# A change to a kernel

A Trainium2 kernel in raw Bass. Each change is traced through the code before it is run; then its result is given, and at the end why.

## The inputs

From the reference program:

~~~python
kernel_name = 'mk_seq_postln_d2_jaxref_r8_1ee4e5'
~~~

The reference program's inputs, by name, type and shape:

~~~text
L0_attn_x: float32 [4, 1024, 128]
L0_attn_W0: float32 [256, 128]
L0_attn_b0: float32 [256]
L0_attn_W1: float32 [256, 128]
L0_attn_b1: float32 [256]
L0_ffn_wg: float32 [8, 128]
L0_ffn_w1: float32 [8, 256, 128]
L0_ffn_w3: float32 [8, 256, 128]
L0_ffn_w2: float32 [8, 128, 256]
L1_attn_Wq: float32 [128, 512]
L1_attn_Wk: float32 [128, 64]
L1_attn_Wv: float32 [128, 64]
L1_attn_Wo: float32 [256, 128]
L1_ffn_gate_w: float32 [8, 128]
L1_ffn_gate_b: float32 [8]
L1_ffn_w1: float32 [8, 128, 256]
L1_ffn_b1: float32 [8, 256]
L1_ffn_w2: float32 [8, 256, 128]
L1_ffn_b2: float32 [8, 128]
~~~

## The kernel

This version passes the check below. Parts that the changes do not touch are left out, as marked.

~~~python
from contextlib import ExitStack
import numpy as np
import concourse.bass as bass
from concourse import mybir
F32 = mybir.dt.float32
F32R = mybir.dt.float32r
ALU = mybir.AluOpType
ACT = mybir.ActivationFunctionType
AX = mybir.AxisListType
P = 128
BATCH = 4
SEQ = 1024
CH = 512
NC = SEQ // CH
NT = SEQ // P
TPC = CH // P
E = 8
HALF = 2
UNITS = NC * E * HALF
LAG = 4
NU, NB, NX = 4, 6, 8
NP = 3
QT = 2
NQ = NT // QT
PAIRS = 5
HEADS, KV, HD = 8, 2, 32
G = HEADS // KV
ROT = HD // 4
RH = ROT // 2
NH = HEADS + KV
QKV = HEADS * HD + 2 * KV * HD
# ... lines 32 to 40 stand in the diff
    return k // NT * (NT - 1) + k % NT
def unit(n):
    c, eh = divmod(n, E * HALF)
    return c, eh, slice(c * CH, (c + 1) * CH)
def woven(main, side, start, every, close=1):
    out, side, due = [], list(side), start
    for n, step in enumerate(main):
        out.append(step)
        if n >= due and side:
            out.append(side.pop(0))
# ... lines 51 to 74 stand in the diff
    out = [("stack", 0), ("stack", 1)] + turns[0] + [("stack", 2)] + turns[1] + [("stack", 3)]
    return out + woven(turns[2] + turns[3], maxima[:MU // 2], 0, 1) + maxima[MU // 2:] + [("row", 0)]
def attention_steps():
    out, m = [], MU
    for k in range(KV * NC * NT):
        gc, t = divmod(k, NT)
        for q in range(4):
            if q % 2 == 0:
                out.append(("scores", k, q // 2))
            elif k >= 1 and q == 1:
                out.append(("values", k - 1))
            elif k >= 1:
                out.append(("sum", k - 1))
            for _ in range((2, 1, 2, 1)[q]):
                if gc < KV * NC - 1 and m < MU * (gc + 2):
                    out.append(("max", m))
                    m += 1
        if gc < KV * NC - 1 and t == NT - 2:
            out.append(("row", gc + 1))
        if gc >= 1 and t < 4:
# ... lines 95 to 106 stand in the diff
    def sb(name, shape, dt=F32, at=None):
        size = int(np.prod(shape[1:])) * 4
# ... lines 109 to 115 left out
    with ctx:
# ... lines 117 to 119 left out
        ps = ctx.enter_context(nc.psum_tensor("ps", [P, 8, CH], F32))
        x_seq = sb("x_seq", [P, SEQ])
        gru_w = sb("gru_w", [P, 2, 2 * P])
        gru_b = sb("gru_b", [P, 2, 2])
        gru_hb = sb("gru_hb", [P, 2, 2])
        route_w = sb("route_w", [P, 2, E])
        route_b = sb("route_b", [P, E])
        up_w = [sb(f"up_w{i}", [P, 2, E * 2 * P], F32R) for i in range(2)]
# ... lines 128 to 130 left out
        down_b = sb("down_b", [2 * E, P])
        qkv_w = sb("qkv_w", [P, QKV])
        ogate_w = sb("ogate_w", [P, HEADS * HD])
        out_w = sb("out_w", [P, KV, P])
# ... lines 135 to 138 left out
        rank = sb("rank", [P, E])
# ... lines 140 to 142 left out
        xT = [sb(f"xT{i}", [P, SEQ]) for i in range(3)]
        xh0, xl0 = sb("xh0", [P, SEQ], F32R), sb("xl0", [P, SEQ], F32R)
        xh2, xl2 = sb("xh2", [P, SEQ], F32R), sb("xl2", [P, SEQ], F32R)
        xh, xl = {0: xh0, 2: xh2}, {0: xl0, 2: xl2}
        resid = sb("resid", [P, SEQ])
        x_tok = sb("x_tok", [P, NT, P])
        out_tok = sb("out_tok", [P, NT, P])
        g_r = sb("g_r", [P, CH], at=where["out_tok"])
# ... lines 151 to 154 left out
        r8 = [sb(f"r8_{i}", [P, NT, E]) for i in range(6)]
        r1 = [sb(f"r1_{i}", [P, NT]) for i in range(6)]
        wstack = sb("wstack", [P, NT, 2 * E], F32R)
        wT = [sb(f"wT{i}", [2 * E, SEQ], F32R) for i in range(2)]
        mpart = sb("mpart", [P, KV, G, NT, NC])
# ... lines 160 to 162 left out
        gT = sb("gT", [P, KV, SEQ])
        rden = sb("rden", [P, TPC, G])
        dsum = sb("dsum", [P, CH])
        val = sb("val", [P, NT, KV * HD])
        qk = sb("qk", [P, NT, NH * HD])
        g_a = sb("g_a", [P, CH], at=where["qk"])
        g_z = sb("g_z", [P, CH], at=where["qk"] + 4 * CH)
        g_s = sb("g_s", [P, CH], at=where["qk"] + 8 * CH)
        hid = sb("hid", [P, SEQ], at=where["qk"] + 12 * CH)
        kT = sb("kT", [3 * HD + 1, KV, SEQ], F32R)
        region = where["kT"]
        qT = sb("qT", [3 * HD + 1, KV * NC, G, CH], F32R)
# ... lines 175 to 183 left out
        e_hh = sb("e_hh", [P, NX, CH], F32R, at=region + 4 * CH * (1 + NU + NB))
        e_hl = sb("e_hl", [P, NX, CH], F32R, at=region + 4 * CH * (1 + NU + NB + NX))
# ... lines 186 to 196 stand in the diff
        names = [f"norm{i}_{x}" for i in range(4) for x in ("in", "turned", "var", "rstd", "done", "back")]
        names += [f"{x}{i}_made" for i in range(3) for x in ("xh", "xT", "xl")]
        names += [f"route{i}_{x}" for i in range(2) for x in ("mm", "logit", "exp", "weight", "turned", "wT")]
# ... lines 200 to 207 stand in the diff
        turn_sems = range(s[names[0]].num, s[names[-1]].num + 1)
        assert len(turn_sems) == len(names)
        raws = [("up0", up_w[0]), ("gate_up", gate_up_w), ("down0", down_w[0]),
                ("up1", up_w[1]), ("down1", down_w[1])]
        PAIR_ORDER = (PAIRS - 1,) + tuple(range(PAIRS - 1))
        def headT(pair, q):
# ... lines 214 to 224 stand in the diff
                return ordinal(m // MU) * MU + m % MU
            max_bank, before = {}, {}
# ... lines 227 to 244 left out
            with nc.Block() as block:
                @block.tensor
                def _(pe):
                    def mm3(to, w, k, xhi, xlo, start=True, stop=True):
                        cols = slice(k * P, (k + 1) * P)
                        pe.matmul(to, w[:, 0, cols], xhi, start=start, stop=False)
# ... lines 251 to 285 stand in the diff
                        pe.wait_ge(s[f"norm{i}_done"], c + 1)
# ... lines 287 to 308 stand in the diff
                        c, eh, tok = unit(n)
                        m = n // HALF
# ... lines 311 to 317 stand in the diff
                            pe.wait_ge(s[f"norm{1 + 2 * i}_in"], c)
# ... lines 319 to 333 stand in the diff
                            pe.wait_ge(s["pv_read"], KV * NC)
                        if n < UNITS:
                            c, eh, tok = unit(n)
                            if n % HALF == 0:
                                spread(0, n)
                            if n >= 2:
                                pe.wait_ge(s["mix0_h"], n - 1)
                            mm3(ps[:, 2 * (n % 2)], up_w[0], eh, xh0[:, tok], xl0[:, tok])
                            mm3(ps[:, 2 * (n % 2) + 1], gate_up_w, eh, xh0[:, tok], xl0[:, tok])\
                                .then_inc(s["mix0_mm"], 1)
# ... lines 344 to 385 stand in the diff
                            for t in range(QT):
                                mm = pe.transpose(ps[0:3 * HD, HEADB + n % 4, (j * QT + t) * P:(j * QT + t + 1) * P],
                                                  stack[:, q % 2, t, 2 * pair + j].bitcast(F32), ident[:])
                        mm.then_inc(s["heads_turned"], 1)
                    def max_(m):
                        g, j, t, c = max_unit(m)
                        n = max_ordinal(m)
                        if m == 0:
                            pe.wait_ge(s["headT_made"], NQ // NC * PAIRS)
                        if m == MU // NC:
                            pe.wait_ge(s["headT_made"], (NQ - 1) * PAIRS + 1)
                        if before[m]:
                            pe.wait_ge(s["max_red"], before[m])
                        if inverted[m]:
# ... lines 400 to 406 stand in the diff
                        pe.wait_ge(s["max_neg"], ordinal(gc) + 1)
                        pe.transpose(ps[0:G * TPC, MAXB, 0:P], mneg[:, gc], ident[:]).then_inc(s["mrow_turned"], 1)
                    def scores(k, p):
                        gc, t = divmod(k, NT)
                        if t == 0 and p == 0 and gc >= 1:
                            pe.wait_ge(s["mrow_placed"], 16 * (ordinal(gc) + 1))
                        for j in (2 * p, 2 * p + 1):
# ... lines 414 to 424 stand in the diff
                        for j in range(G):
                            mm = pe.matmul(ps[j * HD:(j + 1) * HD, OB], val[:, t, g * HD:(g + 1) * HD],
                                           prob[k % NP][:, j], start=t == 0, stop=t == NT - 1)
                        mm.then_inc(s["pv_mm"], 1)
# ... lines 429 to 439 left out
                    def invert(gc):
# ... lines 441 to 443 left out
                        mm.then_inc(s["den_turned"], 1)
                    def gated(gc):
                        pe.wait_ge(s["rden_made"], gc + 1)
                        for t in range(TPC):
                            for j in range(G):
                                mm = pe.matmul(ps[j * HD:(j + 1) * HD, DB[gc], t * P:(t + 1) * P],
# ... lines 450 to 460 stand in the diff
                               weights=weights, mix0=mix0, mix1=mix1, qkv=qkv, ogate=ogate, turn_heads=turn_heads,
                               max=max_, row=row, scores=scores, values=values, denominators=denominators,
                               invert=invert, gated=gated, project_out=project_out)
# ... lines 464 to 467 left out
                def _(act):
                    def split(n):
# ... lines 470 to 498 stand in the diff
                        if n >= NX:
                            act.wait_ge(s[f"mix{i}_down"], n - NX + 1)
                        act.activation(e_hh[:, n % NX], e_h[:, n % NB], ACT.Copy).then_inc(s[f"mix{i}_hi"], 1)
# ... lines 502 to 509 left out
                    def mix1(n):
                        if n == 0 and experts0:
                            act.wait_ge(s["mix0_down"], UNITS)
                        if n < UNITS:
                            eh = n % (E * HALF)
                            act.wait_ge(s["mix1_mm"], n + 1)
# ... lines 516 to 518 left out
                               .then_inc(s["mix1_act"], 1)
# ... lines 520 to 533 stand in the diff
                        act.wait_ge(s["rope_done"], q + 1)
                        if q >= 2:
                            act.wait_ge(s["heads_turned"], PAIRS * (q - 1))
                        x = qk[:, q * QT:(q + 1) * QT].rearrange("p t (h f) -> p t h f", f=HD)
                        act.activation(stack[:, q % 2, :, :, 0:HD], x, ACT.Copy).then_inc(s["stack_act"], 1)
# ... lines 539 to 567 left out
                def _(vec):
# ... lines 569 to 574 left out
                    def then(ins):
                        marked(ins)
                        last_marked()
                    def split(n):
                        vec.wait_ge(s["hi_made"], n + 1)
                        w = raws[n][1]
# ... lines 581 to 593 stand in the diff
                            marked(vec.scalar_tensor_tensor(g_s[:], g_s[:], 0.5, g_r[:], ALU.add, ALU.add))
# ... lines 595 to 602 left out
                        else:
# ... lines 604 to 606 left out
                            vec.scalar_tensor_tensor(to, to, 0.5, x_seq[:, c * CH:(c + 1) * CH], ALU.mult, ALU.add)\
# ... lines 608 to 614 stand in the diff
                            last = vec.bn_stats(stats[:, t], tile[t % TPC])
                        then(last)
                        for t in ts:
                            last = vec.bn_aggr(mv[:, t], stats[:, t])
                        then(last)
                        vec.tensor_scalar(var_eps[:, cs], mv[:, cs, 1], EPS, None, ALU.add)\
# ... lines 621 to 627 stand in the diff
                                                     ALU.subtract, ALU.mult)
                        last.then_inc(s[f"norm{i}_done"], 1)
                    def norm_back(i, c):
                        if i == 1:
# ... lines 632 to 656 stand in the diff
                            then(vec.tensor_tensor(eq, eq, ranks, ALU.mult))
# ... lines 658 to 664 stand in the diff
                            return
                        last_marked()
                        if part == 1:
                            first_of(pr, m1, oh1)
                        elif part == 2:
                            then(vec.scalar_tensor_tensor(ex, oh1, -2.0, pr, ALU.mult, ALU.add))
                            first_of(ex, m2, oh2)
                        elif part == 3:
                            then(vec.tensor_tensor(oh1, oh1, oh2, ALU.add))
                            marked(vec.tensor_tensor(pr, pr, oh1, ALU.mult))
                            if i == 0:
                                last_marked()
                                then(vec.tensor_tensor(sm, m1, m2, ALU.add))
                                then(vec.reciprocal(tmp, sm))
# ... lines 679 to 687 stand in the diff
                        if eh == E * HALF - 1:
                            if i == 0 and ("norm_turn", 2) in held:
                                vec.wait_ge(s["norm2_turned"], NC)
# ... lines 691 to 697 stand in the diff
                            vec.wait_ge(s["mix0_act"], n + 1)
# ... lines 699 to 701 left out
                            vec.tensor_tensor(e_h[:, n % NB], e_t[:], ps[:, 2 * (n % 2) + 1], ALU.mult)\
                               .then_inc(s["mix0_h"], 1)
# ... lines 704 to 706 left out
                    def mix1(n):
# ... lines 708 to 715 left out
                        if n >= LAG:
# ... lines 717 to 723 stand in the diff
                            vec.wait_ge(s["heads_turned"], PAIRS * (q - 1))
# ... lines 725 to 734 left out
                        vec.tensor_tensor(x2, x2c, x1s, ALU.add).then_inc(s["rope_done"], 1)
# ... lines 736 to 741 left out
                        vec.tensor_tensor(to[:, :, ks, 2 * HD:3 * HD], x[:, :, ks], hi[:, :, ks], ALU.subtract)\
                           .then_inc(s["stack_vec"], 1)
                    def max_(m):
                        g, j, t, c = max_unit(m)
                        vec.wait_ge(s["max_mm"], max_ordinal(m) + 1)
                        vec.tensor_reduce(mpart[:, g, j, t, c:c + 1], ps[:, max_bank[m]], AX.X, ALU.max)\
# ... lines 748 to 756 stand in the diff
                    def sum_(k):
# ... lines 758 to 765 left out
                        to = psum[1][:, 1]
# ... lines 767 to 773 stand in the diff
                    def invert(gc):
                        vec.wait_ge(s["den_turned"], gc + 1)
# ... lines 776 to 782 stand in the diff
                        vec.tensor_tensor(to, to, ps[:, DB[gc]], ALU.mult).then_inc(s["att_made"], 1)
# ... lines 784 to 790 stand in the diff
                               max=max_, row=row, sum=sum_, take_out=take_out, invert=invert,
                               gated=gated, project_out=project_out)
# ... lines 793 to 870 left out
        with nc.Block() as block:
# ... lines 872 to 890 left out
            def _(pool):
# ... lines 892 to 896 left out
                pool.affine_select(out=pick_f[:], in_=pick_f[:], compare_op=ALU.not_equal, fill=1.0,
                                   base=0, pattern=[[-1, E]], channel_multiplier=1).then_inc(const_made, 1)
# ... lines 899 to 916 stand in the diff
    split = lambda a: np.ascontiguousarray(a.astype(np.float32).reshape(NT, P, RH).transpose(1, 0, 2))
# ... lines 918 to 942 left out
def kernel(**inputs):
# ... lines 944 to 947 left out
    ins = {k: nc.dram_tensor(f"in_{k}", v.shape, mybir.dt.from_np(v.dtype), kind="ExternalInput").ap()
# ... lines 949 to 953 left out
~~~

## The check

Each version is built for the chip and then run in the instruction-level simulator with its race detector on. The run must end, and the outputs must be finite and agree with the reference within bounds. A version can fail by a data race, a semaphore race, a deadlock, NaN or inf, wrong values, a read of memory that it has not written, or a refusal by the build. The simulator fills memory that was never written with NaN and refuses most reads of bytes that still belong to an earlier tile.

## Change 1, to the kernel above

~~~diff
--- before.py
+++ after.py
@@ -32,9 +32,13 @@
 MU = G * TPC * NC
 EPS = 1e-5
 SCALE = float(HD) ** -0.5
+PROJ_OPS = TPC + KV
+def group_and_chunk(gc):
+    c, g = divmod(gc, KV)
+    return g, c
 def max_unit(m):
     gc, u = divmod(m, MU)
-    g, qc = divmod(gc, NC)
+    g, qc = group_and_chunk(gc)
     c, jt = divmod(u, G * TPC)
     return g, jt // TPC, qc * TPC + jt % TPC, c
 def summed(k):
@@ -51,24 +55,22 @@
             goes_on = side and side[0][0] in ("state", "choose") and side[0][-1] > 0
             due = n + (close if goes_on else every)
     return out + side
-def recurrence_steps():
+def recurrence_steps(c):
     out = []
-    for k in range(2 * NC):
-        out += [("gate", k), ("hidden", k)] + [("state", k, part) for part in range(4 + k // NC)]
-    return out + [("next_x",)] + norm_steps(0) + route_steps(0)
-def norm_steps(i):
-    out = []
-    for c in range(NC):
-        out += [("norm_turn", i, c), ("norm_apply", i, c)] + [("norm_back", i, c)] * (i < 3)
-    return out
-def route_steps(i):
-    return [("logits", i)] + [("choose", i, part) for part in range(5)] + [("weights", i, c) for c in range(NC)]
+    for k in (2 * c, 2 * c + 1):
+        out += [("gate", k), ("hidden", k)] + [("state", k, part) for part in range(4 + k % 2)]
+    return out + [("next_x",)] * (c == NC - 1) + norm_steps(0, c) + route_steps(0, c)
+def norm_steps(i, c):
+    return [("norm_turn", i, c), ("norm_apply", i, c)] + [("norm_back", i, c)] * (i < 3)
+def route_steps(i, c):
+    return [("logits", i, c)] + [("choose", i, c, part) for part in range(5)] + [("weights", i, c)]
 def first_expert_steps():
     return [("mix0", n) for n in range(UNITS + LAG)]
 def second_expert_steps():
     return [("mix1", n) for n in range(UNITS + LAG)]
-def project_steps():
-    return norm_steps(1) + [("qkv", t) for t in range(NT)] + [("ogate", k) for k in range(KV * NC)]
+def project_steps(c):
+    return norm_steps(1, c) + [("qkv", t) for t in range(c * TPC, (c + 1) * TPC)] \
+        + [("ogate", g, c) for g in range(KV)]
 def head_steps():
     turns = [[("turn_heads", q, n) for n in range(PAIRS)] for q in range(NQ)]
     maxima = [("max", m) for m in range(MU)]
@@ -95,12 +97,13 @@
             out.append((("take_out", "denominators", "invert", "gated")[t], gc - 1))
     last = KV * NC - 1
     return out + [("values", KV * NC * NT - 1), ("sum", KV * NC * NT - 1), ("take_out", last)]
-def join_steps():
+def last_part_steps():
     last = KV * NC - 1
-    return [("denominators", last), ("invert", last), ("gated", last)] + [("project_out", c) for c in range(NC)] \
-        + norm_steps(2) + route_steps(1)
+    return [(name, last) for name in ("denominators", "invert", "gated")]
+def join_steps(c):
+    return [("project_out", c)] + norm_steps(2, c) + route_steps(1, c)
 def last_norm_steps():
-    return norm_steps(3) + [("store", c) for c in range(NC)]
+    return norm_steps(3, 0) + norm_steps(3, 1) + [("store", c) for c in range(NC)]
 def build_network(nc, d, out):
     ctx = ExitStack()
     place = [nc.sbuf_base]
@@ -186,11 +189,7 @@
         assert max(ends) <= nc.sbuf_usable_end, (max(ends), nc.sbuf_usable_end)
         RNN, MAXB, OB, SB0 = 4, 0, 2, 5
         DB = (3,) * (KV * NC - 1) + (7,)
-        NORM_TURN = {0: 4, 1: 7, 2: 7, 3: 7}
-        NORM_BACK = {0: 4, 1: 3, 2: 7}
-        ROUTE = {0: 4, 1: 7}
-        SPREAD, DOWN, OUTB = 4, 6, 7
-        PROJ = (3, 7)
+        SPREAD, DOWN = 4, 6
         HEADB = 2
         const_made, vec_const = sem("const_made"), sem("vec_const")
         small_in, raw_in = sem("small_in"), [sem(f"raw_in{n}") for n in range(5)]
@@ -200,8 +199,8 @@
         names += [f"mix{i}_{x}" for i in range(2) for x in ("mm", "act", "h", "hi", "lo", "down")]
         names += """gate_mm gate_made hidden_mm hidden_made gru_state gru_sum vec_step
             hi_made lo_made
-            qkv_mm qkv_read rope_done stack_act stack_vec heads_turned headT_made
-            ogate_mm ogate_done max_mm max_red max_neg mrow_turned mrow_made mrow_placed
+            proj_mm proj_read rope_done stack_act stack_vec heads_turned headT_made
+            max_mm max_red max_neg mrow_turned mrow_made mrow_placed
             score_mm prob_made pv_mm pv_read pair_summed third_summed fourth_summed den_mm den_read den_turned rden_made
             rden_mm att_made wo_mm out_stored next_in ones_row""".split()
         s = {n: sem(n) for n in names}
@@ -214,11 +213,25 @@
             if pair < G * KV // 2:
                 g, j = divmod(2 * pair, G)
                 c, half = divmod(q, 2)
-                return qT[0:3 * HD, g * NC + c, j:j + 2, half * QT * P:(half + 1) * QT * P]
+                return qT[0:3 * HD, c * KV + g, j:j + 2, half * QT * P:(half + 1) * QT * P]
             return kT[0:3 * HD, :, q * QT * P:(q + 1) * QT * P]
         def turn(steps, b=None, nxt=None):
             held = set(x for st in steps for x in (st[0], st[:2]))
             attention, experts0, experts1 = "scores" in held, "mix0" in held, "mix1" in held
+            first, final = not attention, not experts0
+            x_of = {0: xT[0], 1: xT[1], 2: xT[0 if final else 2]}
+            xh_of, xl_of = ({0: a[0], 2: a[0 if final else 2]} for a in (xh, xl))
+            wT_of = (wT[0], wT[0 if final else 1])
+            def bank(what, c):
+                if what in ("gate", "norm0", "back0", "route0"):
+                    return 7 if first else RNN
+                if what in ("out", "norm2", "back2", "route1"):
+                    return (4, 3)[c] if final else 7
+                return 3 if what == "back1" and not (first and c == 0) else 7
+            def proj_bank(n):
+                return 7 if first and n < PROJ_OPS else (3, 7)[n % 2]
+            def proj_ordinal(t):
+                return t // TPC * PROJ_OPS + t % TPC
             def ordinal(gc):
                 return gc - 1 if gc else (KV * NC - 1 if attention else 0)
             def max_ordinal(m):
@@ -251,35 +264,39 @@
                         pe.matmul(to, w[:, 1, cols], xhi, start=False, stop=False)
                         return pe.matmul(to, w[:, 0, cols], xlo, start=False, stop=stop)
                     def gate(k):
-                        layer, c = divmod(k, NC)
+                        c, layer = divmod(k, 2)
                         if k == 0 and not attention:
                             pe.wait_ge(small_in, SMALL)
                             pe.wait_ge(const_made, 4)
                             pe.wait_ge(vec_const, 3)
                         if k >= 1:
                             pe.wait_ge(s["gru_state"], k)
+                        if layer == 0 and c >= 1:
+                            pe.wait_ge(s["route0_wT"], c)
                         x = (x_seq if layer == 0 else hid)[:, c * CH:(c + 1) * CH]
-                        pe.matmul(ps[:, RNN], gru_w[:, layer, 0:P], x, start=True, stop=True)\
+                        pe.matmul(ps[:, bank("gate", 0)], gru_w[:, layer, 0:P], x, start=True, stop=True)\
                           .then_inc(s["gate_mm"], 1)
                     def hidden(k):
-                        layer, c = divmod(k, NC)
+                        c, layer = divmod(k, 2)
                         pe.wait_ge(s["gate_made"], k + 1)
                         x = (x_seq if layer == 0 else hid)[:, c * CH:(c + 1) * CH]
-                        pe.matmul(ps[:, RNN], gru_w[:, layer, P:2 * P], x, start=True, stop=True)\
+                        pe.matmul(ps[:, bank("gate", 0)], gru_w[:, layer, P:2 * P], x, start=True, stop=True)\
                           .then_inc(s["hidden_mm"], 1)
                     def norm_turn(i, c):
-                        pe.wait_ge(s[f"norm{i}_in"], NC if i in (0, 2) else c + 1)
+                        pe.wait_ge(s[f"norm{i}_in"], c + 1)
                         if c >= 1:
                             pe.wait_ge(s[f"norm{i}_done"], c)
-                            if i in (0, 2):
-                                pe.wait_ge(s[f"xT{i}_made"], c)
+                            if i == 1:
+                                pe.wait_ge(s["proj_read"], c * PROJ_OPS)
                         elif i == 1 and experts1:
                             pe.wait_ge(s["route1_wT"], NC)
+                        elif i == 1:
+                            pe.wait_ge(s["route0_wT"], NC)
                         elif i == 3 and "ogate" in held:
-                            pe.wait_ge(s["ogate_done"], KV * NC)
+                            pe.wait_ge(s["proj_read"], NC * PROJ_OPS)
                         for t in range(TPC):
                             tok = (c * TPC + t) * P
-                            mm = pe.transpose(ps[:, NORM_TURN[i], t * P:(t + 1) * P],
+                            mm = pe.transpose(ps[:, bank(f"norm{i}", c), t * P:(t + 1) * P],
                                               resid[:, tok:tok + P], ident[:])
                         mm.then_inc(s[f"norm{i}_turned"], 1)
                     def norm_back(i, c):
@@ -287,22 +304,19 @@
                         if c >= 1:
                             pe.wait_ge(s[f"xT{i}_made"], c)
                         for t in range(TPC):
-                            mm = pe.transpose(ps[:, NORM_BACK[i], t * P:(t + 1) * P],
+                            mm = pe.transpose(ps[:, bank(f"back{i}", c), t * P:(t + 1) * P],
                                               x_tok[:, c * TPC + t], ident[:])
                         mm.then_inc(s[f"norm{i}_back"], 1)
-                    def logits(i):
-                        x = xT[2 * i]
-                        pe.wait_ge(s[f"xT{2 * i}_made"], NC)
-                        for t in range(NT):
-                            mm = pe.matmul(ps[:, ROUTE[i], t * E:(t + 1) * E], x[:, t * P:(t + 1) * P],
-                                           route_w[:, i], start=True, stop=True)
+                    def logits(i, c):
+                        pe.wait_ge(s[f"xT{2 * i}_made"], c + 1)
+                        for t in range(c * TPC, (c + 1) * TPC):
+                            mm = pe.matmul(ps[:, bank(f"route{i}", c), t * E:(t + 1) * E],
+                                           x_of[2 * i][:, t * P:(t + 1) * P], route_w[:, i], start=True, stop=True)
                         mm.then_inc(s[f"route{i}_mm"], 1)
                     def weights(i, c):
-                        pe.wait_ge(s[f"route{i}_weight"], 1)
-                        if c >= 1:
-                            pe.wait_ge(s[f"route{i}_wT"], c)
+                        pe.wait_ge(s[f"route{i}_weight"], c + 1)
                         for t in range(TPC):
-                            mm = pe.transpose(ps[0:2 * E, ROUTE[i], t * P:(t + 1) * P],
+                            mm = pe.transpose(ps[0:2 * E, bank(f"route{i}", c), t * P:(t + 1) * P],
                                               wstack[:, c * TPC + t].bitcast(F32), ident[:])
                         mm.then_inc(s[f"route{i}_turned"], 1)
                     def spread(i, n):
@@ -311,7 +325,7 @@
                         if m >= 2:
                             pe.wait_ge(s[f"mix{i}_h"], 2 * (m - 1))
                         pe.matmul(ps[:, SPREAD + m % 2], pick[:, eh // HALF:eh // HALF + 1].broadcast_to([2 * E, P]),
-                                  wT[i][:, tok], start=True, stop=True)
+                                  wT_of[i][:, tok], start=True, stop=True)
                     def down(i, n):
                         c, eh, tok = unit(n)
                         if eh == 0 and c >= 1:
@@ -319,15 +333,16 @@
                         if eh == 0 and i == 1:
                             if c == 0 and experts0:
                                 pe.wait_ge(s["norm1_in"], NC)
-                            pe.matmul(ps[:, DOWN], down_b[:], wT[1][:, tok].bitcast(F32), start=True, stop=False)
+                            pe.matmul(ps[:, DOWN], down_b[:], wT_of[1][:, tok].bitcast(F32), start=True, stop=False)
                         pe.wait_ge(s[f"mix{i}_hi"], n + 1)
                         pe.wait_ge(s[f"mix{i}_lo"], n + 1)
                         mm3(ps[:, DOWN], down_w[i], eh, e_hh[:, n % NX], e_hl[:, n % NX],
                             start=i == 0 and eh == 0, stop=eh == E * HALF - 1).then_inc(s[f"mix{i}_down"], 1)
                     def mix0(n):
+                        if n < UNITS and n % (E * HALF) == 0:
+                            pe.wait_ge(s["route0_wT"], unit(n)[0] + 1)
+                            pe.wait_ge(s["xl0_made"], unit(n)[0] + 1)
                         if n == 0:
-                            pe.wait_ge(s["route0_wT"], NC)
-                            pe.wait_ge(s["xl0_made"], NC)
                             if not attention:
                                 pe.wait_ge(s["lo_made"], len(raws))
                         if n == 1 and attention:
@@ -344,42 +359,41 @@
                         if n >= LAG:
                             down(0, n - LAG)
                     def mix1(n):
-                        if n == 0:
-                            pe.wait_ge(s["route1_wT"], NC)
-                            pe.wait_ge(s["xl2_made"], NC)
-                            if experts0:
-                                pe.wait_ge(s["mix0_h"], UNITS)
+                        if n < UNITS and n % (E * HALF) == 0:
+                            pe.wait_ge(s["route1_wT"], unit(n)[0] + 1)
+                            pe.wait_ge(s["xl2_made"], unit(n)[0] + 1)
+                        if n == 0 and experts0:
+                            pe.wait_ge(s["mix0_h"], UNITS)
+                        if n == 2 and final:
+                            pe.wait_ge(s["pv_read"], KV * NC)
                         if n < UNITS:
                             c, eh, tok = unit(n)
                             if n % HALF == 0:
                                 spread(1, n)
                             if n >= 3:
                                 pe.wait_ge(s["mix1_act"], n - 2)
-                            mm3(ps[:, n % 3], up_w[1], eh, xh2[:, tok], xl2[:, tok]).then_inc(s["mix1_mm"], 1)
+                            mm3(ps[:, n % 3], up_w[1], eh, xh_of[2][:, tok], xl_of[2][:, tok]).then_inc(s["mix1_mm"], 1)
                         if n >= LAG:
                             down(1, n - LAG)
                     def qkv(t):
-                        if t == 0:
-                            pe.wait_ge(s["xT1_made"], NC)
-                        if t >= 2:
-                            pe.wait_ge(s["qkv_read"], t - 1)
-                        pe.matmul(ps[:, PROJ[t % 2], 0:QKV], xT[1][:, t * P:(t + 1) * P], qkv_w[:],
-                                  start=True, stop=True).then_inc(s["qkv_mm"], 1)
-                    def ogate(k):
-                        g, c = divmod(k, NC)
-                        if k < 2:
-                            pe.wait_ge(s["qkv_read"], NT - 1 + k)
-                        else:
-                            pe.wait_ge(s["ogate_done"], k - 1)
-                        pe.matmul(ps[:, PROJ[k % 2]], ogate_w[:, g * P:(g + 1) * P],
-                                  xT[1][:, c * CH:(c + 1) * CH], start=True, stop=True).then_inc(s["ogate_mm"], 1)
+                        n = proj_ordinal(t)
+                        if t % TPC == 0:
+                            pe.wait_ge(s["xT1_made"], t // TPC + 1)
+                        project(n, ps[:, proj_bank(n), 0:QKV], xT[1][:, t * P:(t + 1) * P], qkv_w[:])
+                    def project(n, to, lhsT, rhs):
+                        if n % PROJ_OPS:
+                            pe.wait_ge(s["proj_read"], n if proj_bank(n - 1) == proj_bank(n) else n - 1)
+                        pe.matmul(to, lhsT, rhs, start=True, stop=True).then_inc(s["proj_mm"], 1)
+                    def ogate(g, c):
+                        n = c * PROJ_OPS + TPC + g
+                        project(n, ps[:, proj_bank(n)], ogate_w[:, g * P:(g + 1) * P], xT[1][:, c * CH:(c + 1) * CH])
                     def turn_heads(q, turned):
                         n, pair = q * PAIRS + turned, PAIR_ORDER[turned]
                         if turned == 0:
                             pe.wait_ge(s["stack_act"], 2 * (q + 1))
                             pe.wait_ge(s["stack_vec"], q + 1)
                         if n == 0:
-                            pe.wait_ge(s["ogate_done"], KV * NC)
+                            pe.wait_ge(s["proj_read"], NC * PROJ_OPS)
                         if n >= 4:
                             pe.wait_ge(s["headT_made"], n - 3)
                         for j in range(2):
@@ -400,7 +414,7 @@
                             pe.wait_ge(s["att_made"], inverted[m])
                         if m % MU == 0 and ordinal(m // MU) >= 1:
                             pe.wait_ge(s["mrow_made"], ordinal(m // MU))
-                        pe.matmul(ps[:, max_bank[m]], qT[0:3 * HD, g * NC + t // TPC, j, t % TPC * P:(t % TPC + 1) * P],
+                        pe.matmul(ps[:, max_bank[m]], qT[0:3 * HD, m // MU, j, t % TPC * P:(t % TPC + 1) * P],
                                   kT[0:3 * HD, g, c * CH:(c + 1) * CH], start=True, stop=True)\
                           .then_inc(s["max_mm"], 1)
                     def row(gc):
@@ -414,11 +428,11 @@
                             n = k * G + j
                             if n >= 3:
                                 pe.wait_ge(s["prob_made"], n - 2)
-                            pe.matmul(ps[:, SB0 + n % 3], kT[:, gc // NC, t * P:(t + 1) * P], qT[:, gc, j],
+                            pe.matmul(ps[:, SB0 + n % 3], kT[:, group_and_chunk(gc)[0], t * P:(t + 1) * P], qT[:, gc, j],
                                       start=True, stop=True).then_inc(s["score_mm"], 1)
                     def values(k):
                         gc, t = divmod(k, NT)
-                        g = gc // NC
+                        g = group_and_chunk(gc)[0]
                         pe.wait_ge(s["prob_made"], G * (k + 1))
                         if t == 0 and gc >= 1:
                             pe.wait_ge(s["pv_read"], gc)
@@ -450,11 +464,11 @@
                                                rden[:, t, j:j + 1].broadcast_to([P, HD]), ident[:], start=True, stop=True)
                         mm.then_inc(s["rden_mm"], 1)
                     def project_out(c):
-                        pe.wait_ge(s["att_made"], KV * NC)
+                        pe.wait_ge(s["att_made"], KV * (c + 1))
                         if c >= 1:
-                            pe.wait_ge(s["norm2_in"], c)
+                            pe.wait_ge(s["route1_wT"], c)
                         for g in range(KV):
-                            mm = pe.matmul(ps[:, OUTB], out_w[:, g], gT[:, g, c * CH:(c + 1) * CH],
+                            mm = pe.matmul(ps[:, bank("out", c)], out_w[:, g], gT[:, g, c * CH:(c + 1) * CH],
                                            start=g == 0, stop=g == KV - 1)
                         mm.then_inc(s["wo_mm"], 1)
                     own = dict(gate=gate, hidden=hidden, norm_turn=norm_turn, norm_back=norm_back, logits=logits,
@@ -470,29 +484,29 @@
                         act.wait_ge(raw_in[n], 16)
                         act.activation(raws[n][1][:, 0], raw[:, n], ACT.Copy).then_inc(s["hi_made"], 1)
                     def gate(k):
-                        layer = k // NC
+                        layer = k % 2
                         act.wait_ge(s["gate_mm"], k + 1)
-                        act.activation(g_z[:], ps[:, RNN], ACT.Tanh, scale=0.5, bias=gru_hb[:, layer, 0:1])\
+                        act.activation(g_z[:], ps[:, bank("gate", 0)], ACT.Tanh, scale=0.5, bias=gru_hb[:, layer, 0:1])\
                            .then_inc(s["gate_made"], 1)
                     def hidden(k):
-                        layer = k // NC
+                        layer = k % 2
                         act.wait_ge(s["hidden_mm"], k + 1)
-                        act.activation(g_s[:], ps[:, RNN], ACT.Tanh, scale=0.5, bias=gru_hb[:, layer, 1:2])\
+                        act.activation(g_s[:], ps[:, bank("gate", 0)], ACT.Tanh, scale=0.5, bias=gru_hb[:, layer, 1:2])\
                            .then_inc(s["hidden_made"], 1)
                     def norm_back(i, c):
                         tok = slice(c * CH, (c + 1) * CH)
                         act.wait_ge(s[f"norm{i}_back"], c + 1)
                         if i != 1:
-                            act.activation(xh[i][:, tok], ps[:, NORM_BACK[i]], ACT.Copy).then_inc(s[f"xh{i}_made"], 1)
-                        act.activation(xT[i][:, tok], ps[:, NORM_BACK[i]], ACT.Copy).then_inc(s[f"xT{i}_made"], 1)
-                    def choose(i, part):
-                        if part > 0:
-                            return
-                        act.wait_ge(s[f"route{i}_logit"], 1)
-                        act.activation(r8[1][:], r8[0][:], ACT.Exp).then_inc(s[f"route{i}_exp"], 1)
+                            act.activation(xh_of[i][:, tok], ps[:, bank(f"back{i}", c)], ACT.Copy).then_inc(s[f"xh{i}_made"], 1)
+                        act.activation(x_of[i][:, tok], ps[:, bank(f"back{i}", c)], ACT.Copy).then_inc(s[f"xT{i}_made"], 1)
+                    def choose(i, c, part):
+                        if part == 0:
+                            ts = slice(c * TPC, (c + 1) * TPC)
+                            act.wait_ge(s[f"route{i}_logit"], c + 1)
+                            act.activation(r8[1][:, ts], r8[0][:, ts], ACT.Exp).then_inc(s[f"route{i}_exp"], 1)
                     def weights(i, c):
                         act.wait_ge(s[f"route{i}_turned"], c + 1)
-                        act.activation(wT[i][:, c * CH:(c + 1) * CH], ps[0:2 * E, ROUTE[i]], ACT.Copy)\
+                        act.activation(wT_of[i][:, c * CH:(c + 1) * CH], ps[0:2 * E, bank(f"route{i}", c)], ACT.Copy)\
                            .then_inc(s[f"route{i}_wT"], 1)
                     def hi(i, n):
                         act.wait_ge(s[f"mix{i}_h"], n + 1)
@@ -520,14 +534,16 @@
                         if 1 <= n <= UNITS:
                             hi(1, n - 1)
                     def qkv(t):
-                        act.wait_ge(s["qkv_mm"], t + 1)
-                        act.activation(qk[:, t], ps[:, PROJ[t % 2], 0:NH * HD], ACT.Copy)
-                        act.activation(val[:, t], ps[:, PROJ[t % 2], NH * HD:QKV], ACT.Copy).then_inc(s["qkv_read"], 1)
-                    def ogate(k):
-                        g, c = divmod(k, NC)
-                        act.wait_ge(s["ogate_mm"], k + 1)
-                        act.activation(gT[:, g, c * CH:(c + 1) * CH], ps[:, PROJ[k % 2]], ACT.Silu)\
-                           .then_inc(s["ogate_done"], 1)
+                        n = proj_ordinal(t)
+                        act.wait_ge(s["proj_mm"], n + 1)
+                        act.activation(qk[:, t], ps[:, proj_bank(n), 0:NH * HD], ACT.Copy)
+                        act.activation(val[:, t], ps[:, proj_bank(n), NH * HD:QKV], ACT.Copy)\
+                           .then_inc(s["proj_read"], 1)
+                    def ogate(g, c):
+                        n = c * PROJ_OPS + TPC + g
+                        act.wait_ge(s["proj_mm"], n + 1)
+                        act.activation(gT[:, g, c * CH:(c + 1) * CH], ps[:, proj_bank(n)], ACT.Silu)\
+                           .then_inc(s["proj_read"], 1)
                     def stack_(q):
                         if q == 0:
                             act.wait_ge(s["mix1_down" if experts1 else "mix0_down"], UNITS)
@@ -581,13 +597,13 @@
                         vec.tensor_tensor(w[:, 1], raw[:, n], w[:, 0].bitcast(F32), ALU.subtract)\
                            .then_inc(s["lo_made"], 1)
                     def state(k, part):
-                        layer, c = divmod(k, NC)
+                        c, layer = divmod(k, 2)
                         to = (hid if layer == 0 else resid)[:, c * CH:(c + 1) * CH]
                         if part == 0:
                             vec.wait_ge(s["gate_made"], k + 1)
                             vec.tensor_scalar(g_a[:], g_z[:], -0.5, 0.5, ALU.mult, ALU.add)
                             vec.wait_ge(s["hidden_made"], k + 1)
-                            vec.tensor_scalar(g_r[:], ps[:, RNN], gru_b[:, layer, 1:2], 0.0, ALU.add, ALU.max)
+                            vec.tensor_scalar(g_r[:], ps[:, bank("gate", 0)], gru_b[:, layer, 1:2], 0.0, ALU.add, ALU.max)
                             marked(vec.tensor_scalar(g_s[:], g_s[:], 0.0, 0.5, ALU.min, ALU.mult))
                         elif part == 1:
                             last_marked()
@@ -608,7 +624,7 @@
                                .then_inc(s["norm0_in"], 1)
                     def norm_turn(i, c):
                         vec.wait_ge(s[f"norm{i}_turned"], c + 1)
-                        tile = [ps[:, NORM_TURN[i], t * P:(t + 1) * P] for t in range(TPC)]
+                        tile = [ps[:, bank(f"norm{i}", c), t * P:(t + 1) * P] for t in range(TPC)]
                         ts = range(TPC * c, TPC * (c + 1))
                         cs = slice(TPC * c, TPC * (c + 1))
                         for t in ts:
@@ -621,7 +637,7 @@
                            .then_inc(s[f"norm{i}_var"], 1)
                     def norm_apply(i, c):
                         vec.wait_ge(s[f"norm{i}_rstd"], c + 1)
-                        tile = [ps[:, NORM_TURN[i], t * P:(t + 1) * P] for t in range(TPC)]
+                        tile = [ps[:, bank(f"norm{i}", c), t * P:(t + 1) * P] for t in range(TPC)]
                         to = out_tok if i == 3 else x_tok
                         for t in range(TPC * c, TPC * (c + 1)):
                             last = vec.tensor_scalar(to[:, t], tile[t % TPC], mv[:, t, 0:1], rstd[:, t:t + 1],
@@ -632,25 +648,27 @@
                             return
                         tok = slice(c * CH, (c + 1) * CH)
                         vec.wait_ge(s[f"xT{i}_made"], c + 1)
-                        vec.tensor_tensor(xl[i][:, tok], xT[i][:, tok], xh[i][:, tok].bitcast(F32), ALU.subtract)\
+                        vec.tensor_tensor(xl_of[i][:, tok], x_of[i][:, tok], xh_of[i][:, tok].bitcast(F32), ALU.subtract)\
                            .then_inc(s[f"xl{i}_made"], 1)
                     def over(x):
-                        return x.rearrange("p (t e) -> p t e", e=1).broadcast_to([P, NT, E])
-                    def logits(i):
-                        lg, pr, mx = r8[0][:], r8[2][:], r1[0][:]
-                        vec.wait_ge(s[f"route{i}_mm"], 1)
-                        got = ps[:, ROUTE[i], 0:NT * E].rearrange("p (t e) -> p t e", e=E)
+                        return x.rearrange("p (t e) -> p t e", e=1).broadcast_to([P, TPC, E])
+                    def logits(i, c):
+                        ts = slice(c * TPC, (c + 1) * TPC)
+                        lg, pr, mx = r8[0][:, ts], r8[2][:, ts], r1[0][:, ts]
+                        vec.wait_ge(s[f"route{i}_mm"], c + 1)
+                        got = ps[:, bank(f"route{i}", c), c * TPC * E:(c + 1) * TPC * E].rearrange("p (t e) -> p t e", e=E)
                         if i == 0:
                             then(vec.tensor_copy(pr, got))
                         else:
-                            bias = route_b[:].rearrange("p (t e) -> p t e", t=1).broadcast_to([P, NT, E])
+                            bias = route_b[:].rearrange("p (t e) -> p t e", t=1).broadcast_to([P, TPC, E])
                             then(vec.tensor_tensor(pr, got, bias, ALU.add))
                         then(vec.tensor_reduce(mx, pr, AX.X, ALU.max))
                         vec.tensor_tensor(lg, pr, over(mx), ALU.subtract).then_inc(s[f"route{i}_logit"], 1)
-                    def choose(i, part):
-                        ex, pr, eq, oh1, oh2 = (r[:] for r in r8[1:])
-                        sm, m1, v, m2, tmp = (r[:] for r in r1[1:])
-                        ranks = rank[:].rearrange("p (t e) -> p t e", t=1).broadcast_to([P, NT, E])
+                    def choose(i, c, part):
+                        ts = slice(c * TPC, (c + 1) * TPC)
+                        ex, pr, eq, oh1, oh2 = (r[:, ts] for r in r8[1:])
+                        sm, m1, v, m2, tmp = (r[:, ts] for r in r1[1:])
+                        ranks = rank[:].rearrange("p (t e) -> p t e", t=1).broadcast_to([P, TPC, E])
                         def first_of(x, m, oh):
                             then(vec.tensor_reduce(m, x, AX.X, ALU.max))
                             then(vec.tensor_tensor(eq, x, over(m), ALU.is_equal))
@@ -658,7 +676,7 @@
                             then(vec.tensor_reduce(v, eq, AX.X, ALU.max))
                             marked(vec.tensor_tensor(oh, eq, over(v), ALU.is_equal))
                         if part == 0:
-                            vec.wait_ge(s[f"route{i}_exp"], 1)
+                            vec.wait_ge(s[f"route{i}_exp"], c + 1)
                             then(vec.tensor_reduce(sm, ex, AX.X, ALU.add))
                             then(vec.reciprocal(tmp, sm))
                             marked(vec.tensor_tensor(pr, ex, over(tmp), ALU.mult))
@@ -679,9 +697,9 @@
                                 marked(vec.tensor_tensor(pr, pr, over(tmp), ALU.mult))
                         else:
                             if i == 1 and ("logits", 0) in held:
-                                vec.wait_ge(s["route0_turned"], NC)
-                            then(vec.tensor_copy(wstack[:, :, 0:E], pr))
-                            vec.tensor_tensor(wstack[:, :, E:2 * E], pr, wstack[:, :, 0:E].bitcast(F32),
+                                vec.wait_ge(s["route0_turned"], c + 1)
+                            then(vec.tensor_copy(wstack[:, ts, 0:E], pr))
+                            vec.tensor_tensor(wstack[:, ts, E:2 * E], pr, wstack[:, ts, 0:E].bitcast(F32),
                                               ALU.subtract).then_inc(s[f"route{i}_weight"], 1)
                     def add_down(i, n):
                         c, eh, tok = unit(n)
@@ -691,7 +709,7 @@
                             if i == 1 and ("norm_turn", 1) in held:
                                 vec.wait_ge(s["norm1_turned"], NC)
                             vec.wait_ge(s[f"mix{i}_down"], n + 1)
-                            vec.tensor_tensor(resid[:, tok], xT[2 * i][:, tok], ps[:, DOWN], ALU.add)\
+                            vec.tensor_tensor(resid[:, tok], x_of[2 * i][:, tok], ps[:, DOWN], ALU.add)\
                                .then_inc(s[f"norm{1 + 2 * i}_in"], 1)
                     def mix0(n):
                         if n < UNITS:
@@ -717,7 +735,7 @@
                             add_down(1, n - LAG)
                     def stack_(q):
                         cs = slice(q * QT, (q + 1) * QT)
-                        vec.wait_ge(s["qkv_read"], QT * (q + 1))
+                        vec.wait_ge(s["proj_read"], proj_ordinal(QT * (q + 1) - 1) + 1)
                         if q == 0:
                             vec.wait_ge(s["mix1_down" if experts1 else "mix0_down"], UNITS)
                         if q >= 2:
@@ -748,9 +766,10 @@
                            .then_inc(s["max_red"], 1)
                     def row(gc):
                         n = ordinal(gc)
+                        g, c = group_and_chunk(gc)
                         vec.wait_ge(s["max_red"], (n + 1) * MU)
                         vec.tensor_reduce(mneg[:, gc].rearrange("p (j t) -> p j t", j=G),
-                                          mpart[:, gc // NC, :, gc % NC * TPC:(gc % NC + 1) * TPC],
+                                          mpart[:, g, :, c * TPC:(c + 1) * TPC],
                                           AX.X, ALU.max, negate=True).then_inc(s["max_neg"], 1)
                         vec.wait_ge(s["mrow_turned"], n + 1)
                         vec.tensor_copy(mrow[:, gc], ps[0:G * TPC, MAXB, 0:P]).then_inc(s["mrow_made"], 1)
@@ -767,7 +786,7 @@
                         vec.tensor_tensor(to, to if t >= 2 else prob[(k - 1) % NP][:, 3], prob[k % NP][:, 3], ALU.add)\
                            .then_inc(s["fourth_summed"], 1)
                     def take_out(gc):
-                        g, c = divmod(gc, NC)
+                        g, c = group_and_chunk(gc)
                         to = gT[:, g, c * CH:(c + 1) * CH]
                         vec.wait_ge(s["pv_mm"], NT * (gc + 1))
                         vec.tensor_tensor(to, to, ps[:, OB], ALU.mult).then_inc(s["pv_read"], 1)
@@ -776,7 +795,7 @@
                         one_of_head = ps[:, DB[gc]].rearrange("p (t j f) -> p t j f", t=TPC, j=G)[:, :, :, 0]
                         vec.reciprocal(rden[:], one_of_head).then_inc(s["rden_made"], 1)
                     def gated(gc):
-                        g, c = divmod(gc, NC)
+                        g, c = group_and_chunk(gc)
                         to = gT[:, g, c * CH:(c + 1) * CH]
                         vec.wait_ge(s["rden_mm"], gc + 1)
                         vec.wait_ge(s["pv_read"], gc + 1)
@@ -784,7 +803,7 @@
                     def project_out(c):
                         tok = slice(c * CH, (c + 1) * CH)
                         vec.wait_ge(s["wo_mm"], c + 1)
-                        vec.tensor_tensor(resid[:, tok], xT[1][:, tok], ps[:, OUTB], ALU.add)\
+                        vec.tensor_tensor(resid[:, tok], xT[1][:, tok], ps[:, bank("out", c)], ALU.add)\
                            .then_inc(s["norm2_in"], 1)
                     own = dict(split=split, state=state, norm_turn=norm_turn, norm_apply=norm_apply,
                                norm_back=norm_back, logits=logits, choose=choose, mix0=mix0, mix1=mix1, stack=stack_,
@@ -899,18 +918,27 @@
                 pool.wait_ge(const_made, 3)
                 pool.affine_select(out=pick_f[:], in_=pick_f[:], compare_op=ALU.not_equal, fill=1.0,
                                    base=-E, pattern=[[-1, E]], channel_multiplier=1).then_inc(const_made, 1)
+        G0, G1 = (recurrence_steps(c) for c in range(NC))
+        P0, P1 = (project_steps(c) for c in range(NC))
+        J0, J1 = (join_steps(c) for c in range(NC))
+        experts, half = first_expert_steps(), UNITS // NC
         splits = [("split", n) for n in range(len(raws))]
-        side = woven(recurrence_steps(), splits, 2, 2)
-        turn(side + first_expert_steps() + project_steps() + head_steps(), nxt=1)
+        turn(woven(G0, splits, 2, 2)
+             + woven(experts[:half], G1, 0, 1)
+             + woven(experts[half:], P0, LAG, 1)
+             + P1 + head_steps(), nxt=1)
         clear()
-        beside_c = woven(attention_steps(), recurrence_steps(), 24, 8)
-        beside_d = woven(first_expert_steps(), join_steps(), 2, 2)
-        beside_e = woven(second_expert_steps(), project_steps(), 0, 2)
+        beside_c = woven(attention_steps(), G0 + G1, 24, 7)
+        beside_d = woven(experts, last_part_steps() + J0 + J1, 2, 2)
+        beside_e = woven(second_expert_steps(), P0 + P1, 0, 2)
         beside_h = woven(head_steps(), last_norm_steps(), 3, 3)
         with nc.Fori(0, BATCH - 1) as b:
             turn(beside_c + beside_d + beside_e + beside_h, b=b, nxt=(b + 2) % BATCH)
             clear()
-        turn(attention_steps() + join_steps() + second_expert_steps() + last_norm_steps(), b=BATCH - 1)
+        steps = attention_steps()
+        through = steps.index(("gated", KV - 1)) + 1
+        turn(woven(steps, J0, through, 4) + woven(second_expert_steps(), last_part_steps() + J1, 0, 1)
+             + last_norm_steps(), b=BATCH - 1)
 def rotary_table():
     inv = (1.0 / np.float32(10000.0) ** (np.arange(0, ROT, 2, dtype=np.float32) / np.float32(ROT)))
     freqs = np.arange(SEQ, dtype=np.float32)[:, None] * inv.astype(np.float32)[None, :]
~~~

### Trace

1. The hunks in diff order:
   - Helpers: `PROJ_OPS` = 6. `group_and_chunk` makes gc chunk-major.
   - Step lists: recurrence, norm, route, project and join are cut per chunk c. `last_part_steps` is split off.
   - Banks: `bank`, `proj_bank` and `x_of`/`xh_of`/`xl_of`/`wT_of` replace the constants. `proj_mm`/`proj_read` replace four semaphores. `headT` indexes qT by `c * KV + g`.
   - PE: gate/hidden order and the new `route0_wT` wait; norm_turn waits; logits and weights per chunk; mix0/mix1 waits per chunk; project; max/scores/values indices; project_out.
   - ACT: the same functions with new banks, chunked r8[1], wT and proj_read.
   - Vector: state, norm, chunked r8/r1/wstack, row, take_out, gated, project_out. `add_down` changes only its source tensor.
   - Order: the weaves of the first turn, the loop turn and the final turn.

2. Do the head indices agree? `headT` writes qT index `c * KV + g`. `max_` reads `m // MU`, which is gc. `group_and_chunk(gc)` gives `c, g = divmod(gc, 2)`, so gc = 0..3 means (g,c) = (0,0), (1,0), (0,1), (1,1). Scores, values, row, take_out and gated use that function. The index closes. `project_out(0)` needs both groups of chunk 0, which are gc 0 and 1, and waits `att_made` >= 2; chunk 1 waits 4.

3. First turn, bank 7: can recurrence for chunk 1 collide with mix0? mix0 uses banks 0 to 3, `SPREAD` 4 and 5, `DOWN` 6. Gate, norm0, back0 and route0 all go to 7. gate(2) waits `route0_wT` >= 1, which follows the last ACT read of bank 7 for chunk 0. Logits waits `xT0_made` >= c+1, and weights waits `route0_weight` >= c+1, after the vector read. Each change of user has its wait.

4. First turn, projections: n = 0..5 use bank 7 and n = 6..11 use (3,7)[n%2]. For n = 1, `proj_bank(0) == proj_bank(1)`, so the wait is `proj_read` >= 1. For n = 7 the banks differ from n = 6, so the wait is 6, already covering the previous chunk. For n = 8 the wait is 7, past n = 6 on the same bank. n = 0 and 6 are led by `xT1_made`. norm_turn(1,1) waits `proj_read` >= 6. `stack_(q)` waits `proj_ordinal(2q+1)+1`: q = 0 gives 2, q = 1 gives 4, q = 2 gives 8, q = 3 gives 10. These agree with six operations per chunk.

5. First turn, placement: `experts[:16]` takes 16 of the 24 G1 steps and the other 8 follow before mix0(16). mix0(16) waits `route0_wT` >= 2 and `xl0_made` >= 2, both made by steps already placed. P0 starts after main index LAG = 4 of the second half, after mix0(20). norm_turn(1,0) needs `norm1_in` >= 1, from unit 15's `add_down`, paired with mix0(19). That order is possible.

6. qk aliases g_a, g_z, g_s and hid. qkv(0) writes qk on ACT after `proj_mm`, which follows `xT1_made`, `norm1_back`, `norm1_done` and `norm1_turned`; the vector engine has finished state(3) by then. The chain orders them.

7. Loop turn, experts beside the join: `beside_d = woven(experts, last_part_steps() + J0 + J1, 2, 2)`. The side list is denominators, invert, gated; then J0 = project_out(0), norm_turn(2,0), norm_apply, norm_back, logits, choose 0..4, weights; then J1 beginning project_out(1), norm_turn(2,1).

   Running `woven` by main index: denominators after 2, invert 4, gated 6, project_out(0) 8, norm_turn(2,0) 10, norm_apply 12, norm_back 14, logits 16, choose part 0 after 18. Then `goes_on` makes the gap 1: parts 1, 2, 3, 4 after 19, 20, 21, 22. weights follows after 24, project_out(1) after 26, norm_turn(2,1) after 28.

8. Does a mix0 step before 26 need anything from J1? The unchanged vector code of `add_down` has, at `eh == E * HALF - 1`:
   `if i == 0 and ("norm_turn", 2) in held: vec.wait_ge(s["norm2_turned"], NC)`.
   `held` collects `st[:2]`, and `("norm_turn", 2, c)[:2]` is `("norm_turn", 2)`, so the condition is true in the loop turn. unit(15) is c = 0, eh = 15. The call line in the vector mix0 is left out; PE's `down(0, n - LAG)` puts unit 15 at mix0(19). The vector queue therefore waits there for `norm2_turned` >= 2.

9. Who makes the second increment? norm_turn(2,1) on PE, after `pe.wait_ge(s["norm2_in"], c + 1)` = 2. The second `norm2_in` comes from the vector project_out(1), placed after mix0(26), behind the blocked wait in the same in-order queue. The vector engine waits on itself through PE.

10. Could the hidden call come late enough to escape? PE's down(0,16) sits in mix0(20) and, with eh = 0 and c = 1, waits `norm1_in` >= 1, which that `add_down` gives. PE cannot pass mix0(20) without it, and PE's project_out(1) is after 26. The cycle holds for any place of the call.

11. Did the earlier list avoid this? Its side was denominators, invert, gated, project_out(0), project_out(1), norm steps of chunk 0, then norm_turn(2,1) at position 8, placed after mix0(2 + 16 = 18), one step before mix0(19). The wait for NC fitted that list exactly. The new list moves chunk 1 behind chunk 0's routing while the wait stays NC.

12. Remaining places: in `beside_e`, mix1(0) waits `route1_wT` >= 1 and both chunks are made by then. Final turn: experts0 is false, and the `add_down` condition for i = 1 needs norm_turn 1, which is absent, so no such wait. Nothing there precedes the loop turn.

13. Weighing: the first turn appears ordered, and the first trip of the loop reaches mix0(19) with a closed cycle between vector `norm2_turned` >= 2 and PE `norm2_in` >= 2. It does not depend on timing. The forecast is a hang in the loop turn.

Verdict before the run: it deadlocks (chance of passing: 3 in 100).

### Result

The version failed with a data race.

~~~text
PsumBankConflict: PSUM bank conflict (core 0): PE WRITE(ps) and the earlier DVE READ(ps) both use PSUM bank 7, partitions 0-31, and nothing orders them: the earlier instruction is DVE instruction #538 and engine PE is only synchronized with DVE instructions through #537.
Prior Instruction I-5283 : DVE TensorTensor wait:S[pv_read]>=4 out=[dt.float32@gT_107_set+1536:[[2048, 128], [1, 512]]] in=[dt.float32@gT_107_set+1536:[[2048, 128], [1, 512]], dt.float32@ps_set+3584:[[4096, 128], [1, 512]]] op=AluOpType.mult  update:S[att_made]++1
Current Instruction I-2820 :  PE Matmult wait:S[att_made]>=2 out=[dt.float32@ps_set+3584:[[4096, 128], [1, 512]]] in=[dt.float32@gT_107_set:[[2048, 128], [1, 512]], dt.float32@out_w_64_set:[[256, 128], [1, 128]]] start_tensor_calc=True stop_tensor_calc=False tile_size=(128, 128) tile_position=(0, 0) 
~~~

## Trying a fix

The message has PE's first project_out(0) matmul, waiting `att_made` >= 2, write bank 7 (3584 / 512), while the earlier DVE read of bank 7 is `gated(3)`: gT+1536 is g = 1, c = 1, and `DB[3]` is 7. That read makes the fourth `att_made`. The change lowered the wait from `KV * NC` to `KV * (c + 1)`; it covers the gT data of chunk 0 but not the bank, which `bank("out", 0)` makes 7 unless `final`. There project_out must wait for 4; in the final turn bank 4 lets the count 2 stand. Delaying this wait leaves the banks alone. The deadlock of steps 8 to 10 also stands: `add_down` for unit 15 writes only resid chunk 0, so it needs `norm2_turned` >= `c + 1`.

~~~diff
--- before.py
+++ after.py
@@ -465,5 +465,5 @@
                         mm.then_inc(s["rden_mm"], 1)
                     def project_out(c):
-                        pe.wait_ge(s["att_made"], KV * (c + 1))
+                        pe.wait_ge(s["att_made"], KV * (c + 1 if final else NC))
                         if c >= 1:
                             pe.wait_ge(s["route1_wT"], c)
@@ -706,5 +706,5 @@
                         if eh == E * HALF - 1:
                             if i == 0 and ("norm_turn", 2) in held:
-                                vec.wait_ge(s["norm2_turned"], NC)
+                                vec.wait_ge(s["norm2_turned"], c + 1)
                             if i == 1 and ("norm_turn", 1) in held:
                                 vec.wait_ge(s["norm1_turned"], NC)
~~~

In the loop turn `gated(3)` is listed before project_out(0), so waiting for four adds no cycle and orders the bank. norm_turn(2,0) follows mix0(10) and norm_turn(2,1) follows mix0(28), ahead of the `add_down` calls likely in mix0(19) and mix0(35); each frees its own resid chunk. The remaining risk is the final turn, where J0 in bank 4 runs beside maxima whose `max_bank` is left out, and any left-out wait that still counts whole turns. Chance of passing: 82 in 100.

The patched version passed the check.

The run confirms that the two waits together pass; the patched version was not run on a chip. Neither hunk was tested alone, so the deadlock and its cure rest on the code. The patch cures the race and gives up only the overlap of the loop turn's project_out(0) with `gated(3)`. By the same reasoning `norm1_turned` >= `NC` could take `c + 1`, though it need not: norm_turn(1,1) is placed after mix1(18), one step before the likely `add_down` in mix1(19).

## Why change 1 failed

The deciding rule is the checker's: a PE write and a DVE read of one PSUM bank and the same partitions need an order, whatever operands the write has ready. Before the change, the wait for all `KV * NC` head-chunks protected the bank as well as gT.

The second fault has its own rule: an engine's queue is in order, so a wait must not need an increment that depends on a later step of that same queue. There the old list protected the wait for `NC`, by placing both norm turns before mix0(19).

A chip would be exposed to the race too: the Trainium skill's PSUM page says that such an overlap raises `PSUM_COLLISION`, and the reciprocals could be overwritten before their read. How often the two would overlap was not run.

The trace in hindsight. What step 2 says is true, but it stopped short. It recorded that `project_out(0)` waits `att_made` >= 2 and checked only that gT's two groups were ready. It did not ask what else the old wait guarded. Step 3 traced bank 7 only in the first turn, and step 7 listed `gated` and `project_out(0)` without giving their banks. `DB`'s last entry beside `return (4, 3)[c] if final else 7` shows the clash.

Steps 8 and 9 describe a second fault that the printed lines support, with the place of the `add_down` call inferred. No run showed it: the race at `project_out(0)`, after mix0(8), comes earlier than mix0(19), and the patched version has `c + 1` there. Step 13 was wrong to forecast a hang as the first failure.

Step 10 cites a wait on `norm1_in` >= 1 in `down`. The kernel listing prints it as `pe.wait_ge(s[f"norm{1 + 2 * i}_in"], c)`, which for i = 0 and c = 1 is that wait, so the step holds.

To carry over. When a change lowers a semaphore threshold to what the operand needs, check in every turn which earlier accesses to the output's memory, any access to its PSUM bank by another engine included, the old threshold also covered.
